# A change to a kernel

A Trainium2 kernel in raw Bass. Each change is traced through the code before it is run; then its result is given, and at the end why.

## The inputs

The reference program's inputs, by name, type and shape:

~~~text
x: float32 [8, 256, 1024]
itok_B_0_2: int32 [8]
itok_B_0_23: int32 [8]
L0_cond_W: float32 [1024, 1024]
L0_cond_lora_A: float32 [5, 1024, 32]
L0_cond_lora_B_w: float32 [1024, 32]
L1_cond_W: float32 [1024, 1024]
L1_cond_b: float32 [1024]
L1_cond_lora_As: float32 [32, 1024, 16]
L1_cond_lora_Bs: float32 [32, 16, 1024]
~~~

## The kernel

This version passes the check below. Parts that the changes do not touch are left out, as marked.

~~~python
from contextlib import ExitStack
import concourse.bass as bass
from concourse import mybir
F32 = mybir.dt.float32
F32R = mybir.dt.float32r
I32 = mybir.dt.int32
ALU = mybir.AluOpType
COPY = mybir.ActivationFunctionType.Copy
P = 128
LORA0_SCALE = 16 / 32
LORA1_SCALE = 32 / 16
def two_layer_lora_kernel(nc, x, label0, slot1, w0, a0, b0w, w1, bias, a1, b1, out):
    B, S, D = x.shape
    NL, _, R0 = a0.shape
    NS, _, R1 = a1.shape
    KT = D // P
    ST = S // P
    CH = S
    PAIRS = D // CH
    G1 = B * R1
    NC = D + G1
    BLK = NC // 3
    H = D // 2
    UB = 48
    ONE = UB
    assert (S, D, R0, R1, B) == (256, 1024, 32, 16, 8)
    base = (nc.sbuf_base + 31) // 32 * 32
    HK = KT // 2
    V_HI, V_LO = 0, KT * NC * 4
    R_HI, R_LO = 2 * KT * NC * 4, 3 * KT * NC * 4
    LHS_HI = 4 * KT * NC * 4
    GR = P // 32
    RUN = CH // GR
    SLOT = KT * CH * 4
    LHS_LO = LHS_HI + 2 * SLOT
    RAW = LHS_LO + 2 * SLOT
    B0_ST = RAW + 2 * SLOT
    B0_RAW = B0_ST + KT * P * 4
    EYE = B0_RAW + KT * R0 * 4
    U_SUM = EYE + P * 4
    P_HI = U_SUM + 3 * S * 4
    P_LO = P_HI + D * 4
    Y = P_LO + D * 4
    SMALL = Y + 4 * H * 4
    OP = HK * H * 4
    def at(name, shape, dt, offset):
        size = 4
        for n in shape[1:]:
            size *= n
        assert base + offset + size <= nc.sbuf_usable_end
        return nc.alloc_sbuf_tensor_at(name, shape, dt, offset=base + offset)
    v_hi = at("v_hi", [P, KT, NC], F32R, V_HI)
    v_lo = at("v_lo", [P, KT, NC], F32R, V_LO)
    eye = at("eye", [P, P], F32, EYE)
    index = at("index", [1, 2 * B], I32, SMALL)
    index_f = at("index_f", [1, 2 * B], F32, SMALL + 64)
    index_wrap = at("index_wrap", [1, 2 * B], F32, SMALL + 128)
    index_ok = at("index_ok", [1, 2 * B], I32, SMALL + 192)
    b0a1 = at("b0a1", [R0, R1], F32, SMALL + 256)
    b0a1_all = at("b0a1_all", [R0, G1], F32, SMALL + 320)
    w1_raw = at("w1_raw", [P, KT, KT, P], F32, V_LO)
    a1_raw = at("a1_raw", [P, KT, B, R1], F32, V_LO + KT * D * 4)
    r_hi = at("r_hi", [P, KT, NC], F32R, R_HI)
    r_lo = at("r_lo", [P, KT, NC], F32R, R_LO)
    lhs_hi = at("lhs_hi", [P, 2, KT, CH], F32R, LHS_HI)
    lhs_lo = at("lhs_lo", [P, 2, KT, CH], F32R, LHS_LO)
    raw = at("raw", [P, 2, KT * CH], F32, RAW)
    b0_st = at("b0_st", [P, KT, P], F32R, B0_ST)
    b0_raw = at("b0_raw", [P, KT, R0], F32, B0_RAW)
# ... lines 70 to 94 left out
    with ExitStack() as ctx:
        bank = [ctx.enter_context(nc.psum_tensor(f"bank{n}", [P, 512], F32)) for n in range(8)]
        def sem(name):
            return ctx.enter_context(nc.semaphore(name))
        index_in = sem("index_in")
        b0_in = sem("b0_in")
        w1_first_in = sem("w1_first_in")
        w1_in = [sem(f"w1_in{k}") for k in range(KT)]
        w0_in = [sem(f"w0_in{g}") for g in range(4)]
        a1_in = sem("a1_in")
        raw_in = [sem(f"raw_in{s}") for s in range(2)]
        bias_in = sem("bias_in")
        a0_in = sem("a0_in")
        b1_in = sem("b1_in")
        y_out = [sem(f"y_out{n}") for n in range(4)]
        index_steps = sem("index_steps")
        eye_steps = sem("eye_steps")
        b0_zero = sem("b0_zero")
        b0_hi_made = sem("b0_hi_made")
        b0_lo_made = sem("b0_lo_made")
        w1_eyed = sem("w1_eyed")
        w0_eyed = sem("w0_eyed")
        w1_turned = sem("w1_turned")
        r_hi_made = sem("r_hi_made")
        r_lo_made = sem("r_lo_made")
        w0_hi_made = sem("w0_hi_made")
        w0_lo_made = sem("w0_lo_made")
        v_done = sem("v_done")
        v_hi_made = sem("v_hi_made")
        v_lo_made = sem("v_lo_made")
# ... lines 125 to 164 left out
        z_made = sem("z_made")
        z2_made = sem("z2_made")
        c_done = [sem(f"c_done{n}") for n in range(4)]
        c_made = [sem(f"c_made{n}") for n in range(4)]
        block = ctx.enter_context(nc.Block())
        V_ORDER = [(0, 0), (0, 1), (1, 0), (1, 1), (0, 2), (1, 2)]
        V_BANK = {(e, c): bank[3 * e + c] for e, c in V_ORDER}
        Q_BANK = [bank[3], bank[4], bank[2]]
        BANK_A, BANK_B, BANK_C, BANK_D, BANK_E, U_BANK = bank[:6]
        TURN_BANK = [bank[6], bank[7]]
        V_ALL = 6 * PAIRS
        C11, C12, C21, C22 = range(4)
        def quarter(t, g):
            return t[:, 0, HK * (g % 2):HK * (g % 2) + HK, P * (g // 2):P * (g // 2) + P]
        def v_part(t, r, c, kk):
            k = HK * r + 2 * kk
            return t[:, k:k + 2, H * c:H * c + H]
        @block.sync
        def _(sp):
            w1_v = w1.rearrange("(t p) k -> p t k", p=P)
            w0_v = w0.rearrange("(t p) (g c q) -> p t g c q", p=P, g=GR, c=PAIRS)
            raw_w0 = raw[:, :, :].rearrange("p s (t g q) -> p s t g q", t=KT, g=GR)
            sp.dma_start(w1_raw[:, 0, 0:HK, :], w1_v[:, 0:HK, 0:P]).then_inc(w1_first_in, 16)
            sp.dma_start(w1_raw[:, 0, HK:KT, :], w1_v[:, HK:KT, 0:P]).then_inc(w1_in[0], 16)
            for k in range(KT):
                if k:
                    sp.dma_start(w1_raw[:, k, :, :], w1_v[:, :, P * k:P * k + P]).then_inc(w1_in[k], 16)
                if k % 2 == 0:
                    for t in (k, k + 1):
                        sp.dma_start(raw_w0[:, 0, t, :, :], w0_v[:, t, :, 0, :]).then_inc(w0_in[k // 2], 16)
                if k == 1:
                    sp.dma_start(index[0:1, 0:B], label0.rearrange("(o b) -> o b", o=1)).then_inc(index_in, 16)
                    sp.dma_start(index[0:1, B:2 * B], slot1.rearrange("(o b) -> o b", o=1)).then_inc(index_in, 16)
            def load_w0(c):
                for g in range(GR):
                    sp.dma_start(raw_w0[:, c % 2, :, g, :], w0_v[:, :, g, c, :]).then_inc(raw_in[c % 2], 16)
            sp.wait_ge(index_steps, 4)
            for b in range(B):
                which = sp.value_load(index_ok[0:1, B + b:B + b + 1], min_val=0, max_val=NS - 1)
                src = a1[bass.DynSlice(which, 1), :, :].rearrange("o (t p) r -> p (o t) r", p=P)
                sp.dma_start(a1_raw[:, :, b, :], src).then_inc(a1_in, 16)
            load_w0(1)
            sp.dma_start(b0_raw[:, :, :], b0w.rearrange("(t p) r -> p t r", p=P)).then_inc(b0_in, 16)
            for c in range(2, PAIRS):
                sp.wait_ge(w0_lo_made, 4 * (c - 1))
                load_w0(c)
            def load_x(b):
                for g in range(GR):
                    src = x[bass.DynSlice(b, 1), :, CH * g:CH * g + CH].rearrange("o (sb sl) i -> sl (o sb) i", sl=32)
                    sp.dma_start(raw[32 * g:32 * g + 32, 0, :].rearrange("p (sb i) -> p sb i", i=CH),
                                 src).then_inc(raw_in[0], 16)
            def load_a0(b):
                lab = sp.value_load(index_ok[0:1, bass.DynSlice(b, 1)], min_val=0, max_val=NL - 1)
                for g in range(GR):
                    src = a0[bass.DynSlice(lab, 1), CH * g:CH * g + CH, :].rearrange(
                        "o (c r e) k -> r (o c) (e k)", c=PAIRS, e=2)
                    sp.dma_start(a0_raw[32 * g:32 * g + 32, :, :].rearrange("p (c e) k -> p c (e k)", e=2),
                                 src).then_inc(a0_in, 16)
            def load_b1(b):
                which = sp.value_load(index_ok[0:1, bass.DynSlice(b + B, 1)], min_val=0, max_val=NS - 1)
                src = b1[bass.DynSlice(which, 1), :, :].rearrange("o r n -> (o r) n")
                sp.dma_start(b1_raw[96:96 + R1, :], src).then_inc(b1_in, 16)
            sp.wait_ge(b0_lo_made, 1)
            load_a0(0)
            sp.wait_ge(b1_zeroed, 1)
            sp.dma_start(b1_raw[96 + R1:97 + R1, :], bias.rearrange("(o n) -> o n", o=1)).then_inc(bias_in, 16)
            load_b1(0)
            sp.wait_ge(w0_lo_made, 12)
            load_x(0)
            sp.wait_ge(x_turned, 4)
            load_x(1)
            def store(b, n):
                sp.wait_ge(c_made[n], b + 1)
                dst = out[bass.DynSlice(b, 1), P * (n // 2):P * (n // 2) + P, H * (n % 2):H * (n % 2) + H]
                sp.dma_start(dst.rearrange("o p n -> (o p) n"), y[:, n, :]).then_inc(y_out[n], 16)
            def next_adapters(b):
                sp.wait_ge(ac_a0l_made, b + 1)
                load_a0(b + 1)
                sp.wait_ge(b1_lo_made, b + 1)
                load_b1(b + 1)
            def next_x(b):
                sp.wait_ge(xt_made, 4 * b + 4)
                load_x(b + 2)
            def batch(b):
                next_adapters(b)
                next_x(b)
                for n in (C11, C22, C12, C21):
                    store(b, n)
# ... lines 253 to 263 left out
            for n in range(4):
                sp.wait_ge(y_out[n], 16 * B)
        @block.gpsimd
        def _(pool):
            nc.gpsimd.memset(eye[:, :], 0.0).then_inc(eye_steps, 1)
            pool.wait_ge(eye_steps, 1)
            nc.gpsimd.affine_select(out=eye[:, :], in_=eye[:, :], compare_op=ALU.not_equal, fill=1.0, base=0,
                                    pattern=[[-1, P]], channel_multiplier=1).then_inc(eye_steps, 1)
            pool.wait_ge(eye_steps, 2)
            raw_kgq = raw[:, :, :].rearrange("p s (t g q) -> p s t g q", t=KT, g=GR)
            for k in range(KT):
                pool.wait_ge(w1_in[k] if k else w1_first_in, 16)
                nc.gpsimd.tensor_tensor(w1_raw[:, k, k, :], w1_raw[:, k, k, :], eye[:, :],
                                        ALU.add).then_inc(w1_eyed, 1)
                if k % 2 == 0:
                    g = k // 2
                    pool.wait_ge(w0_in[g], 32)
                    nc.gpsimd.tensor_tensor(raw_kgq[:, 0, k, g, :], raw_kgq[:, 0, k, g, :], eye[:, 0:RUN],
                                            ALU.add).then_inc(w0_eyed, 1)
                if k == 0:
                    nc.gpsimd.memset(b0_st[:, :, :].bitcast(F32), 0.0).then_inc(b0_zero, 1)
            pool.wait_ge(w1_eyed, KT)
            nc.gpsimd.memset(b1_raw[96:128, :], 0.0).then_inc(b1_zeroed, 1)
            pool.wait_ge(b1_zeroed, 1)
            for c in range(1, PAIRS):
                pool.wait_ge(raw_in[c % 2], 64 * (1 + (c == 3)))
                for g in range(GR):
                    there = raw_kgq[:, c % 2, 2 * g + c // 2, g, :]
                    half = RUN * (c % 2)
                    nc.gpsimd.tensor_tensor(there, there, eye[:, half:half + RUN], ALU.add).then_inc(w0_eyed, 1)
            def difference(step, total, new, old, kk, made):
                if step:
                    pool.wait_ge(made, 3 * kk + step)
                one, part, op = ((v_part(v_hi, *new, kk).bitcast(F32), v_part(v_hi, *old, kk), ALU.subtract),
                                 (total, v_part(v_lo, *old, kk), ALU.subtract),
                                 (total, v_part(v_lo, *new, kk), ALU.add))[step]
                nc.gpsimd.tensor_tensor(total, one, part.bitcast(F32), op).then_inc(made, 1)
            def t1_step(n):
                kk, step = divmod(n, 3)
                pool.wait_ge(v_lo_made, 12)
                difference(step, t1_sum[:, 2 * kk:2 * kk + 2, :], (0, 1), (0, 0), kk, t1_steps)
            def t3_step(n):
                kk, step = divmod(n, 3)
                pool.wait_ge(v_lo_made, 18 + 6 * kk)
                difference(step, t3_sum[kk][:, :, :], (1, 1), (0, 1), kk, t3_steps)
            for n in range(6):
# ... lines 310 to 312 left out
            def adapter_columns(b):
                cols = bass.DynSlice(b * R1 + D, R1)
                nc.gpsimd.tensor_copy(ac[:, :, R0:UB], v_hi[:, :, cols].bitcast(F32)).then_inc(ac_c_made, 1)
                nc.gpsimd.tensor_copy(ac[:, :, 64 + R0:64 + UB], v_lo[:, :, cols].bitcast(F32)).then_inc(ac_c_made, 1)
            def b0a1_columns(b):
                nc.gpsimd.tensor_copy(b0a1[:, :], b0a1_all[:, bass.DynSlice(b * R1, R1)]).then_inc(ac_c_made, 1)
            def sums(b):
                def total(j, one, other, op):
                    nc.gpsimd.tensor_tensor(s_sum[:, j, :, :], one, other, op).then_inc(s_sum_made, 1)
                pool.wait_ge(xt_made, 4 * b)
                total(0, xt[:, 2, :, :], xt[:, 3, :, :], ALU.add)
                pool.wait_ge(s_sum_made, 4 * b - 3)
                total(1, s_sum[:, 0, :, :], xt[:, 0, :, :], ALU.subtract)
                total(2, xt[:, 0, :, :], xt[:, 2, :, :], ALU.subtract)
                pool.wait_ge(s_sum_made, 4 * b - 2)
                total(3, xt[:, 1, :, :], s_sum[:, 1, :, :], ALU.subtract)
            pool.wait_ge(v_done, V_ALL)
            for n in range(3, 6):
                t3_step(n)
            pool.wait_ge(q_done, 3)
            nc.gpsimd.memset(ac[:, :, :].bitcast(F32), 0.0).then_inc(ac_zeroed, 1)
            pool.wait_ge(v_lo_made, V_ALL)
            pool.wait_ge(ac_zeroed, 1)
            adapter_columns(0)
            pool.wait_ge(ac_c_made, 2)
            nc.gpsimd.memset(u_st[32:64, :].bitcast(F32), 1.0).then_inc(u_zeroed, 1)
            pool.wait_ge(u_zeroed, 1)
            nc.gpsimd.memset(u_st[96:128, :].bitcast(F32), 0.0).then_inc(u_zeroed, 1)
            pool.wait_ge(u_zeroed, 2)
            pool.wait_ge(q_made, 3)
            nc.gpsimd.tensor_copy(b0a1_all[:, :], q[:, D:NC]).then_inc(b0a1_all_made, 1)
            pool.wait_ge(b0a1_all_made, 1)
            b0a1_columns(0)
# ... lines 346 to 352 left out
            def batch(b):
                pool.wait_ge(u_done, b + 1)
                adapter_columns(b + 1)
                pool.wait_ge(corr_done, b + 1)
                b0a1_columns(b + 1)
                for j in range(4):
                    pool.wait_ge(s_lo_made[j], b)
                sums(b + 1)
            with pool.Fori(1, B - 1) as b:
                batch(b)
        @block.scalar
        def _(act):
            def copy(out_ap, in_ap, made, scale=1.0):
                nc.scalar.activation(out_ap, in_ap, COPY, scale=scale).then_inc(made, 1)
            def w0_hi(c, g):
                act.wait_ge(w0_eyed, 4 * c + g + 1 if c == 0 else 4 * c + 4)
                copy(lhs_hi[:, c % 2, 2 * g:2 * g + 2, :].rearrange("p t (e i) -> p t e i", e=2),
                     raw[:, c % 2, 2 * CH * g:2 * CH * g + 2 * CH].rearrange("p (t i e) -> p t e i", t=2, e=2),
                     w0_hi_made)
            for k in range(KT):
                for h in range(2):
                    act.wait_ge(w1_turned, 2 * k + h + 1)
                    copy(r_hi[:, k, H * h:H * h + H], TURN_BANK[h][:, :], r_hi_made)
                if k % 2 == 0:
                    act.wait_ge(w0_in[k // 2], 32)
                    w0_hi(0, k // 2)
            act.wait_ge(a1_in, 16 * B)
            copy(r_hi[:, :, D:NC], a1_raw[:, :, :, :].rearrange("p t b r -> p t (b r)"), r_hi_made, LORA1_SCALE)
            act.wait_ge(b0_in, 16)
            act.wait_ge(b0_zero, 1)
            copy(b0_st[:, :, 0:R0], b0_raw[:, :, :], b0_hi_made)
            act.wait_ge(raw_in[1], 64)
            for g in range(4):
                w0_hi(1, g)
            for n in range(V_ALL):
                e, c = V_ORDER[n % 6]
                it = 2 * (n // 6) + e
                act.wait_ge(v_done, n + 1)
                copy(v_hi[:, it, BLK * c:BLK * c + BLK], V_BANK[e, c][:, 0:BLK], v_hi_made)
                if n % 6 == 5 and n // 6 + 2 < PAIRS:
                    pair = n // 6 + 2
                    act.wait_ge(raw_in[pair % 2], 64 * (1 + pair % 2))
                    for g in range(4):
                        w0_hi(pair, g)
# ... lines 397 to 401 left out
            def t_high(j, kk, total):
                copy(t_hi[:, j, 2 * kk:2 * kk + 2, :], total, t_hi_made[j])
            def a0_high(b):
                act.wait_ge(a0_in, 64 * b + 64)
                copy(ac[:, :, 0:R0], a0_raw[:, :, :], ac_a0h_made)
            def b1_high(b):
                act.wait_ge(b1_in, 16 * b + 16)
                copy(p_hi[32:64, :], b1_raw[96:128, :], b1_hi_made)
                copy(p_hi[96:128, :], b1_raw[96:128, :], b1_hi_made)
            def a_high(b, g):
                act.wait_ge(xt_made, 4 * b - 3 + g)
                copy(quarter(lhs_hi, g), xt[:, g, :, :], a_hi_made[g])
            def s_high(b, j):
                act.wait_ge(s_sum_made, 4 * b - 3 + j)
                copy(s_hi[:, j, :, :], s_sum[:, j, :, :], s_hi_made[j])
# ... lines 417 to 496 left out
        def _(dve):
            def tt(out_ap, one, other, op, made):
                nc.vector.tensor_tensor(out_ap, one, other, op).then_inc(made, 1)
            def w0_lo(c, g):
                dve.wait_ge(w0_hi_made, 4 * c + g + 1)
                part = lhs_lo[:, c % 2, 2 * g:2 * g + 2, :].rearrange("p t (e i) -> p t e i", e=2)
                hi = lhs_hi[:, c % 2, 2 * g:2 * g + 2, :].rearrange("p t (e i) -> p t e i", e=2).bitcast(F32)
                tt(part, raw[:, c % 2, 2 * CH * g:2 * CH * g + 2 * CH].rearrange("p (t i e) -> p t e i", t=2, e=2),
                   hi, ALU.subtract, w0_lo_made)
            def adapter_numbers():
                dve.wait_ge(index_in, 32)
                nc.vector.tensor_copy(index_f[:, :], index[:, :]).then_inc(index_steps, 1)
                dve.wait_ge(index_steps, 1)
                for n, (lo, hi) in ((NL, (0, B)), (NS, (B, 2 * B))):
                    last = nc.vector.tensor_scalar(index_wrap[:, lo:hi], index_f[:, lo:hi], 0.0, float(n),
                                                   ALU.is_lt, ALU.mult)
                last.then_inc(index_steps, 1)
                dve.wait_ge(index_steps, 2)
                tt(index_f[:, :], index_f[:, :], index_wrap[:, :], ALU.add, index_steps)
                dve.wait_ge(index_steps, 3)
                for n, (lo, hi) in ((NL, (0, B)), (NS, (B, 2 * B))):
                    last = nc.vector.tensor_scalar(index_ok[:, lo:hi], index_f[:, lo:hi], 0.0, float(n - 1),
                                                   ALU.max, ALU.min)
                last.then_inc(index_steps, 1)
            for k in range(KT):
                for h in range(2):
                    dve.wait_ge(r_hi_made, 2 * k + h + 1)
                    tt(r_lo[:, k, H * h:H * h + H], TURN_BANK[h][:, :], r_hi[:, k, H * h:H * h + H].bitcast(F32),
                       ALU.subtract, r_lo_made)
                if k % 2 == 0:
                    w0_lo(0, k // 2)
                if k == 0:
                    adapter_numbers()
            dve.wait_ge(r_hi_made, 2 * KT + 1)
            nc.vector.scalar_tensor_tensor(out=r_lo[:, :, D:NC],
                                           in0=a1_raw[:, :, :, :].rearrange("p t b r -> p t (b r)"),
                                           scalar=LORA1_SCALE, in1=r_hi[:, :, D:NC].bitcast(F32),
                                           op0=ALU.mult, op1=ALU.subtract).then_inc(r_lo_made, 1)
            dve.wait_ge(b0_hi_made, 1)
            tt(b0_st[:, :, 64:64 + R0], b0_raw[:, :, :], b0_st[:, :, 0:R0].bitcast(F32), ALU.subtract, b0_lo_made)
            for g in range(4):
                w0_lo(1, g)
            def turn_x(g, turned, made):
                rows = raw[:, 0, D * (g // 2):D * (g // 2) + D].rearrange("p (sb c r e) -> p sb c e r", sb=GR, c=PAIRS,
                                                                       e=2)
                for half in range(2):
                    c = 2 * (g % 2) + half
                    last = nc.vector.transpose(
                        turned[:, 2 * half:2 * half + 2, :].rearrange("p e (sb s) -> p sb e s", sb=GR).bitcast(I32),
                        rows[:, :, c, :, :].bitcast(I32))
                last.then_inc(made, 1)
            def t2_step(n):
                kk, step = divmod(n, 2)
                total = t2_sum[:, 2 * kk:2 * kk + 2, :]
                if step == 0:
                    dve.wait_ge(t1_steps, 3 * kk + 3)
                    dve.wait_ge(v_lo_made, 18 + 6 * kk)
                    tt(total, v_part(v_hi, 1, 1, kk).bitcast(F32), t1_sum[:, 2 * kk:2 * kk + 2, :], ALU.subtract,
                       t2_steps)
                else:
                    dve.wait_ge(t2_steps, 2 * kk + 1)
                    tt(total, total, v_part(v_lo, 1, 1, kk).bitcast(F32), ALU.add, t2_steps)
            def t4_step(n):
                kk, step = divmod(n, 2)
                total = t4_sum[:, 2 * kk:2 * kk + 2, :]
                if step == 0:
                    dve.wait_ge(t2_steps, 2 * kk + 2)
                    tt(total, v_part(v_hi, 1, 0, kk).bitcast(F32), t2_sum[:, 2 * kk:2 * kk + 2, :], ALU.subtract,
                       t4_steps)
                else:
                    dve.wait_ge(t4_steps, 2 * kk + 1)
                    tt(total, total, v_part(v_lo, 1, 0, kk).bitcast(F32), ALU.add, t4_steps)
            for n in range(V_ALL):
                e, c = V_ORDER[n % 6]
                it = 2 * (n // 6) + e
                dve.wait_ge(v_hi_made, n + 1)
                v_block = v_hi[:, it, BLK * c:BLK * c + BLK].bitcast(F32)
                tt(v_lo[:, it, BLK * c:BLK * c + BLK], V_BANK[e, c][:, 0:BLK], v_block, ALU.subtract, v_lo_made)
                if n == 19 or n == 20:
                    t2_step(n - 19)
# ... lines 577 to 591 left out
            def t_low(j, kk, total):
                dve.wait_ge(t_hi_made[j], kk + 1)
                tt(t_lo[:, j, 2 * kk:2 * kk + 2, :], total, t_hi[:, j, 2 * kk:2 * kk + 2, :].bitcast(F32),
                   ALU.subtract, t_lo_made[j])
            def a0_low(b):
                dve.wait_ge(ac_a0h_made, b + 1)
                tt(ac[:, :, 64:64 + R0], a0_raw[:, :, :], ac[:, :, 0:R0].bitcast(F32), ALU.subtract, ac_a0l_made)
            def b1_low(b):
                dve.wait_ge(b1_hi_made, 2 * b + 2)
                tt(p_lo[32:64, :], b1_raw[96:128, :], p_hi[96:128, :].bitcast(F32), ALU.subtract, b1_lo_made)
            def a_low(b, g):
                dve.wait_ge(a_hi_made[g], b + 1)
                tt(quarter(lhs_lo, g), xt[:, g, :, :], quarter(lhs_hi, g).bitcast(F32), ALU.subtract, a_lo_made[g])
            def s_low(b, j):
                dve.wait_ge(s_hi_made[j], b)
                tt(s_lo[:, j, :, :], s_sum[:, j, :, :], s_hi[:, j, :, :].bitcast(F32), ALU.subtract, s_lo_made[j])
            def turn_next(b, quarters):
                dve.wait_ge(raw_in[0], 64 * b + 128)
                for g in quarters:
                    dve.wait_ge(a_lo_made[g], b)
                    turn_x(g, xt[:, g, :, :], xt_made)
            def u_total(b):
                dve.wait_ge(u_part_made, b + 1)
                tt(u_sum[:, :], U_BANK[0:64, 0:S], u_part[:, :], ALU.add, u_sum_made)
            def h_and_low(b):
                dve.wait_ge(corr_done, b + 1)
                tt(u_sum[32:UB, :], BANK_E[32:UB, 0:S], u_sum[32:UB, :], ALU.add, h_made)
                dve.wait_ge(u_hi_made, b + 1)
                tt(u_st[64:64 + UB, :], u_sum[0:UB, :], u_st[0:UB, :].bitcast(F32), ALU.subtract, u_lo_made)
# ... lines 621 to 624 left out
            for c in range(3):
                dve.wait_ge(q_part_made, c + 1)
                nc.vector.scalar_tensor_tensor(out=q[:, BLK * c:BLK * c + BLK], in0=Q_BANK[c][0:R0, 0:BLK],
                                               scalar=LORA0_SCALE, in1=q_part[:, BLK * c:BLK * c + BLK],
                                               op0=ALU.mult, op1=ALU.add).then_inc(q_made, 1)
            a0_low(0)
            turn_next(1, range(2))
# ... lines 632 to 654 left out
            dve.wait_ge(c_done[C22], 1)
            nc.vector.tensor_copy(y[:, C22, :], BANK_D[:, :]).then_inc(c_made[C22], 1)
            a_low(1, 2)
            def batch(b, final):
# ... lines 659 to 687 left out
                def quarter_out(n, ps, other):
                    dve.wait_ge(c_done[n], b + 1)
                    dve.wait_ge(y_out[n], 16 * b)
                    tt(y[:, n, :], ps[:, :], other[:, :], ALU.add, c_made[n])
# ... lines 692 to 703 left out
        def _(pe):
            def mm(ps, lhsT, rhs, start, stop, more=False):
                return nc.tensor.matmul(ps, lhsT, rhs, start=start, stop=stop, skip_group_check=more)
            def chunk_products(parts, slot, cols, k, rhs_cols):
                hi = lhs_hi[:, slot, k, cols]
                lo = lhs_lo[:, slot, k, cols]
                for ps, rc in zip(parts, rhs_cols):
                    mm(ps, hi, r_hi[:, k, rc], k == 0, False)
                    mm(ps, hi, r_lo[:, k, rc], False, False)
                return [mm(ps, lo, r_hi[:, k, rc], False, k == KT - 1) for ps, rc in zip(parts, rhs_cols)]
            def warm_up(turns):
                for n in range(turns):
                    nc.tensor.transpose(bank[5][:, P * (n % 4):P * (n % 4) + P], eye[:, :], eye[:, :])
            def turn_w1(k):
                for h in range(2):
                    pe.wait_ge(w1_first_in if k == 0 and h == 0 else w1_in[k], 16)
                    if k:
                        pe.wait_ge(r_lo_made, 2 * k - 1 + h)
                    for tile in sorted(range(HK * h, HK * h + HK), key=lambda o: o == k):
                        if tile == k:
                            pe.wait_ge(w1_eyed, k + 1)
                        n = tile - HK * h
                        last = nc.tensor.transpose(TURN_BANK[h][:, P * n:P * n + P], w1_raw[:, k, tile, :],
                                                   eye[:, :])
                    last.then_inc(w1_turned, 1)
            blk = [slice(BLK * c, BLK * c + BLK) for c in range(3)]
            pair_cols = [slice(P * e, P * e + P) for e in range(2)]
            pe.wait_ge(eye_steps, 2)
            warm_up(9)
            turn_w1(0)
            warm_up(4)
            for k in range(KT):
                if k < KT - 1:
                    turn_w1(k + 1)
                pe.wait_ge(r_lo_made, 2 * k + 2)
                pe.wait_ge(w0_lo_made, k // 2 + 1)
                for e in range(2):
                    done = chunk_products([V_BANK[e, c][:, 0:BLK] for c in range(2)], 0, pair_cols[e], k, blk[:2])
                    if k == KT - 1:
                        for d in done:
                            d.then_inc(v_done, 1)
            pe.wait_ge(r_lo_made, 2 * KT + 1)
            for e in range(2):
                for k in range(KT):
                    done = chunk_products([V_BANK[e, 2][:, 0:BLK]], 0, pair_cols[e], k, blk[2:])
                done[0].then_inc(v_done, 1)
            for pair in range(1, PAIRS):
                pe.wait_ge(w0_lo_made, 4 * pair + 4)
                for cs, e in (((0, 1), 0), ((0, 1), 1), ((2,), 0), ((2,), 1)):
                    pe.wait_ge(v_lo_made, 6 * (pair - 1) + V_ORDER.index((e, cs[-1])) + 1)
                    for k in range(KT):
                        done = chunk_products([V_BANK[e, c][:, 0:BLK] for c in cs], pair % 2, pair_cols[e], k,
                                              [blk[c] for c in cs])
                    for d in done:
                        d.then_inc(v_done, 1)
            pe.wait_ge(b0_lo_made, 1)
            for c in range(3):
                pe.wait_ge(v_lo_made, 6 * (PAIRS - 1) + (3, 4, 5)[c])
                for k in range(KT):
                    mm(Q_BANK[c][:, 0:BLK], b0_st[:, k, :], r_hi[:, k, blk[c]], k == 0, False)
                    last = mm(Q_BANK[c][:, 0:BLK], b0_st[:, k, :], r_lo[:, k, blk[c]], False, k == KT - 1)
                last.then_inc(q_done, 1)
            halves = [slice(0, H), slice(H, D)]
            def u_product():
                for k in range(KT):
                    mm(U_BANK[:, 0:S], ac[:, k, :], lhs_hi[:, 0, k, :], k == 0, False)
                    done = mm(U_BANK[:, 0:S], ac[:, k, :], lhs_lo[:, 0, k, :], False, k == KT - 1)
                done.then_inc(u_done, 1)
            def corr():
                mm(BANK_E[32:UB, 0:S], b0a1[:, :], u_sum[0:R0, :], True, True).then_inc(corr_done, 1)
            def low_rank(ps, t, h, done, start=False, on_top=False):
                rows = slice(P * t, P * t + P)
                mm(ps[:, :], u_st[0:64, rows], p_lo[0:64, halves[h]], start, False, on_top)
                mm(ps[:, :], u_st[:, rows], p_hi[:, halves[h]], False, True, on_top).then_inc(done, 1)
            def plain(t, ks):
                for k in ks:
                    hi = lhs_hi[:, 0, k, P * t:P * t + P]
                    lo = lhs_lo[:, 0, k, P * t:P * t + P]
                    for h in range(2):
                        mm(bank[2 * t + h][:, :], hi, v_hi[:, k, halves[h]], k == 0, False)
                        mm(bank[2 * t + h][:, :], hi, v_lo[:, k, halves[h]], False, False)
                    for h in range(2):
                        mm(bank[2 * t + h][:, :], lo, v_hi[:, k, halves[h]], False, False)
            for g in range(4):
                pe.wait_ge(a_lo_made[g], 1)
            pe.wait_ge(v_lo_made, V_ALL - 6)
            plain(0, range(0, 6))
            pe.wait_ge(v_lo_made, V_ALL)
            plain(0, range(6, 8))
            pe.wait_ge(ac_a0l_made, 1)
# ... lines 794 to 807 left out
            for h in range(2):
                low_rank(bank[2 + h], 1, h, c_done[2 + h])
            def product(ps, left, right, start, done=None):
                for k in range(HK):
                    (a_h, a_l), (b_h, b_l) = left(k), right(k)
                    mm(ps[:, :], a_h, b_h, start and k == 0, False, not start)
                    mm(ps[:, :], a_h, b_l, False, False, not start)
                    last = mm(ps[:, :], a_l, b_h, False, k == HK - 1, not start)
                if done is not None:
                    last.then_inc(done, 1)
            def a_of(g):
                def left(k):
                    kt, rows = HK * (g % 2) + k, slice(P * (g // 2), P * (g // 2) + P)
                    return lhs_hi[:, 0, kt, rows], lhs_lo[:, 0, kt, rows]
                return left
            def s_of(j):
                return lambda k: (s_hi[:, j - 1, k, :], s_lo[:, j - 1, k, :])
            def b_of(r, c):
                return lambda k: (v_hi[:, HK * r + k, halves[c]], v_lo[:, HK * r + k, halves[c]])
            def t_of(j):
                return lambda k: (t_hi[:, j - 1, k, :], t_lo[:, j - 1, k, :])
# ... lines 829 to 876 left out
_INS = ["x", "itok_B_0_2", "itok_B_0_23", "L0_cond_W", "L0_cond_lora_A", "L0_cond_lora_B_w",
        "L1_cond_W", "L1_cond_b", "L1_cond_lora_As", "L1_cond_lora_Bs"]
def kernel(**inputs):
# ... lines 880 to 886 left out
    for name in _INS:
        a = _np.ascontiguousarray(inputs[name])
        arrays[f"in_{name}"] = a
        args.append(nc.dram_tensor(f"in_{name}", a.shape, _mybir.dt.from_np(a.dtype), kind="ExternalInput").ap())
    out = nc.dram_tensor("out", inputs["x"].shape, _mybir.dt.float32, kind="ExternalOutput").ap()
# ... lines 892 to 895 left out
~~~

## The check

Each version is built for the chip and then run in the instruction-level simulator with its race detector on. The run must end, and the outputs must be finite and agree with the reference within bounds. A version can fail by a data race, a semaphore race, a deadlock, NaN or inf, wrong values, a read of memory that it has not written, or a refusal by the build. The simulator fills memory that was never written with NaN and refuses most reads of bytes that still belong to an earlier tile.

## Change 1, to the kernel above

~~~diff
--- before.py
+++ after.py
@@ -58,7 +58,10 @@
     index_ok = at("index_ok", [1, 2 * B], I32, SMALL + 192)
     b0a1 = at("b0a1", [R0, R1], F32, SMALL + 256)
     b0a1_all = at("b0a1_all", [R0, G1], F32, SMALL + 320)
-    w1_raw = at("w1_raw", [P, KT, KT, P], F32, V_LO)
+    w1_raw = at("w1_raw", [P, D // 32, CH], F32, V_LO)
+    w1_flat = at("w1_flat", [P, KT * NC], F32, V_LO)
+    eye_w1 = at("eye_w1", [P, KT, 32], F32, P_HI)
+    eye_w0 = at("eye_w0", [P, PAIRS, KT, RUN], F32, Y)
     a1_raw = at("a1_raw", [P, KT, B, R1], F32, V_LO + KT * D * 4)
     r_hi = at("r_hi", [P, KT, NC], F32R, R_HI)
     r_lo = at("r_lo", [P, KT, NC], F32R, R_LO)
@@ -98,8 +101,7 @@
             return ctx.enter_context(nc.semaphore(name))
         index_in = sem("index_in")
         b0_in = sem("b0_in")
-        w1_first_in = sem("w1_first_in")
-        w1_in = [sem(f"w1_in{k}") for k in range(KT)]
+        w1_in = [sem(f"w1_in{c}") for c in range(3)]
         w0_in = [sem(f"w0_in{g}") for g in range(4)]
         a1_in = sem("a1_in")
         raw_in = [sem(f"raw_in{s}") for s in range(2)]
@@ -112,6 +114,8 @@
         b0_zero = sem("b0_zero")
         b0_hi_made = sem("b0_hi_made")
         b0_lo_made = sem("b0_lo_made")
+        eye_w1_steps = sem("eye_w1_steps")
+        eye_w0_steps = sem("eye_w0_steps")
         w1_eyed = sem("w1_eyed")
         w0_eyed = sem("w0_eyed")
         w1_turned = sem("w1_turned")
@@ -168,11 +172,19 @@
         c_made = [sem(f"c_made{n}") for n in range(4)]
         block = ctx.enter_context(nc.Block())
         V_ORDER = [(0, 0), (0, 1), (1, 0), (1, 1), (0, 2), (1, 2)]
+        V_FIRST = [(0, 0), (1, 0), (0, 1), (1, 1), (0, 2), (1, 2)]
         V_BANK = {(e, c): bank[3 * e + c] for e, c in V_ORDER}
         Q_BANK = [bank[3], bank[4], bank[2]]
         BANK_A, BANK_B, BANK_C, BANK_D, BANK_E, U_BANK = bank[:6]
         TURN_BANK = [bank[6], bank[7]]
         V_ALL = 6 * PAIRS
+        R_ORDER = [(c, k) for c in range(3) for k in range(KT)]
+        R_COLS = [slice(BLK * c, min(BLK * c + BLK, D)) for c in range(3)]
+        A1_MADE = 2 * KT + 1
+        def r_count(c, k):
+            return KT * c + k + 1 + (c == 2)
+        def v_place(n):
+            return V_FIRST[n] if n < 6 else V_ORDER[n % 6]
         C11, C12, C21, C22 = range(4)
         def quarter(t, g):
             return t[:, 0, HK * (g % 2):HK * (g % 2) + HK, P * (g // 2):P * (g // 2) + P]
@@ -181,30 +193,35 @@
             return t[:, k:k + 2, H * c:H * c + H]
         @block.sync
         def _(sp):
-            w1_v = w1.rearrange("(t p) k -> p t k", p=P)
-            w0_v = w0.rearrange("(t p) (g c q) -> p t g c q", p=P, g=GR, c=PAIRS)
+            w0_v = w0.rearrange("(p t) (g c q) -> p t g c q", t=KT, g=GR, c=PAIRS)
             raw_w0 = raw[:, :, :].rearrange("p s (t g q) -> p s t g q", t=KT, g=GR)
-            sp.dma_start(w1_raw[:, 0, 0:HK, :], w1_v[:, 0:HK, 0:P]).then_inc(w1_first_in, 16)
-            sp.dma_start(w1_raw[:, 0, HK:KT, :], w1_v[:, HK:KT, 0:P]).then_inc(w1_in[0], 16)
-            for k in range(KT):
-                if k:
-                    sp.dma_start(w1_raw[:, k, :, :], w1_v[:, :, P * k:P * k + P]).then_inc(w1_in[k], 16)
-                if k % 2 == 0:
-                    for t in (k, k + 1):
-                        sp.dma_start(raw_w0[:, 0, t, :, :], w0_v[:, t, :, 0, :]).then_inc(w0_in[k // 2], 16)
-                if k == 1:
-                    sp.dma_start(index[0:1, 0:B], label0.rearrange("(o b) -> o b", o=1)).then_inc(index_in, 16)
-                    sp.dma_start(index[0:1, B:2 * B], slot1.rearrange("(o b) -> o b", o=1)).then_inc(index_in, 16)
+            def load_w0_part(k):
+                for t in (2 * k, 2 * k + 1):
+                    sp.dma_start(raw_w0[:, 0, t, :, :], w0_v[:, t, :, 0, :]).then_inc(w0_in[k], 16)
             def load_w0(c):
                 for g in range(GR):
                     sp.dma_start(raw_w0[:, c % 2, :, g, :], w0_v[:, :, g, c, :]).then_inc(raw_in[c % 2], 16)
+            def load_w1(c):
+                rows = R_COLS[c]
+                for g in range(GR):
+                    src = w1[rows, CH * g:CH * g + CH].rearrange("(ob ol) i -> ol ob i", ol=32)
+                    sp.dma_start(w1_raw[32 * g:32 * g + 32, rows.start // 32:rows.stop // 32, :],
+                                 src).then_inc(w1_in[c], 16)
+            load_w0_part(0)
+            load_w1(0)
+            sp.dma_start(index[0:1, 0:B], label0.rearrange("(o b) -> o b", o=1)).then_inc(index_in, 16)
+            sp.dma_start(index[0:1, B:2 * B], slot1.rearrange("(o b) -> o b", o=1)).then_inc(index_in, 16)
+            for k in range(1, 4):
+                load_w0_part(k)
+            load_w1(1)
             sp.wait_ge(index_steps, 4)
             for b in range(B):
                 which = sp.value_load(index_ok[0:1, B + b:B + b + 1], min_val=0, max_val=NS - 1)
-                src = a1[bass.DynSlice(which, 1), :, :].rearrange("o (t p) r -> p (o t) r", p=P)
+                src = a1[bass.DynSlice(which, 1), :, :].rearrange("o (p t) r -> p (o t) r", p=P)
                 sp.dma_start(a1_raw[:, :, b, :], src).then_inc(a1_in, 16)
+            load_w1(2)
             load_w0(1)
-            sp.dma_start(b0_raw[:, :, :], b0w.rearrange("(t p) r -> p t r", p=P)).then_inc(b0_in, 16)
+            sp.dma_start(b0_raw[:, :, :], b0w.rearrange("(p t) r -> p t r", p=P)).then_inc(b0_in, 16)
             for c in range(2, PAIRS):
                 sp.wait_ge(w0_lo_made, 4 * (c - 1))
                 load_w0(c)
@@ -270,27 +287,70 @@
             nc.gpsimd.affine_select(out=eye[:, :], in_=eye[:, :], compare_op=ALU.not_equal, fill=1.0, base=0,
                                     pattern=[[-1, P]], channel_multiplier=1).then_inc(eye_steps, 1)
             pool.wait_ge(eye_steps, 2)
+            nc.gpsimd.memset(eye_w1[:, :, :], 0.0).then_inc(eye_w1_steps, 1)
+            for g in range(GR):
+                pool.wait_ge(eye_w1_steps, g + 1)
+                nc.gpsimd.affine_select(out=eye_w1[:, :, :], in_=eye_w1[:, :, :], compare_op=ALU.not_equal, fill=1.0,
+                                        base=-32 * g, pattern=[[0, KT], [-1, 32]],
+                                        channel_multiplier=1).then_inc(eye_w1_steps, 1)
+            def make_eye_w0(c):
+                there = eye_w0[:, c, :, :]
+                nc.gpsimd.memset(there, 0.0).then_inc(eye_w0_steps, 1)
+                for g in range(GR):
+                    pool.wait_ge(eye_w0_steps, 5 * c + g + 1)
+                    nc.gpsimd.affine_select(out=there, in_=there, compare_op=ALU.not_equal, fill=1.0,
+                                            base=-(CH * g + RUN * c), pattern=[[1, KT], [-1, RUN]],
+                                            channel_multiplier=KT).then_inc(eye_w0_steps, 1)
             raw_kgq = raw[:, :, :].rearrange("p s (t g q) -> p s t g q", t=KT, g=GR)
-            for k in range(KT):
-                pool.wait_ge(w1_in[k] if k else w1_first_in, 16)
-                nc.gpsimd.tensor_tensor(w1_raw[:, k, k, :], w1_raw[:, k, k, :], eye[:, :],
-                                        ALU.add).then_inc(w1_eyed, 1)
-                if k % 2 == 0:
-                    g = k // 2
-                    pool.wait_ge(w0_in[g], 32)
-                    nc.gpsimd.tensor_tensor(raw_kgq[:, 0, k, g, :], raw_kgq[:, 0, k, g, :], eye[:, 0:RUN],
-                                            ALU.add).then_inc(w0_eyed, 1)
+            def add_eye_w0(c, tiles, count):
+                for g in range(GR):
+                    if count + g:
+                        pool.wait_ge(w0_eyed, count + g)
+                    rows = slice(32 * g, 32 * g + 32)
+                    there = raw_kgq[rows, c % 2, tiles, g, :]
+                    nc.gpsimd.tensor_tensor(there, there, eye_w0[rows, c, tiles, :], ALU.add).then_inc(w0_eyed, 1)
+            def add_eye_w1(c, parts):
+                pool.wait_ge(w1_in[c], 64)
+                for n, (g, first, last) in parts:
+                    if n:
+                        pool.wait_ge(w1_eyed, n)
+                    rows = slice(32 * g, 32 * g + 32)
+                    start = D * 2 * g + (CH + 32) * first
+                    there = w1_flat[rows, start:start + (CH + 32) * (last - first)].rearrange(
+                        "p (k w) -> p k w", w=CH + 32)[:, :, 0:32]
+                    nc.gpsimd.tensor_tensor(there, there, eye_w1[rows, first:last, :], ALU.add).then_inc(w1_eyed, 1)
+            def w0_lo_pool(k):
+                pool.wait_ge(w0_hi_made, k + 1)
+                nc.gpsimd.tensor_tensor(lhs_lo[:, 0, 2 * k:2 * k + 2, :].rearrange("p t (e i) -> p t e i", e=2),
+                                        raw[:, 0, 2 * CH * k:2 * CH * k + 2 * CH].rearrange("p (t i e) -> p t e i",
+                                                                                            t=2, e=2),
+                                        lhs_hi[:, 0, 2 * k:2 * k + 2, :].rearrange("p t (e i) -> p t e i",
+                                                                                   e=2).bitcast(F32),
+                                        ALU.subtract).then_inc(w0_lo_made, 1)
+            make_eye_w0(0)
+            pool.wait_ge(eye_w0_steps, 5)
+            for k in range(4):
+                pool.wait_ge(w0_in[k], 32)
+                add_eye_w0(0, slice(2 * k, 2 * k + 2), 4 * k)
                 if k == 0:
-                    nc.gpsimd.memset(b0_st[:, :, :].bitcast(F32), 0.0).then_inc(b0_zero, 1)
-            pool.wait_ge(w1_eyed, KT)
+                    pool.wait_ge(eye_w1_steps, 5)
+                    add_eye_w1(0, [(0, (0, 0, 8)), (1, (1, 0, 4))])
+                pool.wait_ge(w0_eyed, 4 * k + 4)
+                w0_lo_pool(k)
+            pool.wait_ge(w0_lo_made, 4)
+            add_eye_w1(1, [(2, (1, 4, 8)), (3, (2, 0, 8))])
+            add_eye_w1(2, [(4, (3, 0, 8))])
+            pool.wait_ge(w1_eyed, 5)
+            nc.gpsimd.memset(b0_st[:, :, :].bitcast(F32), 0.0).then_inc(b0_zero, 1)
+            pool.wait_ge(b0_zero, 1)
             nc.gpsimd.memset(b1_raw[96:128, :], 0.0).then_inc(b1_zeroed, 1)
             pool.wait_ge(b1_zeroed, 1)
             for c in range(1, PAIRS):
+                make_eye_w0(c)
+                pool.wait_ge(eye_w0_steps, 5 * c + 5)
                 pool.wait_ge(raw_in[c % 2], 64 * (1 + (c == 3)))
-                for g in range(GR):
-                    there = raw_kgq[:, c % 2, 2 * g + c // 2, g, :]
-                    half = RUN * (c % 2)
-                    nc.gpsimd.tensor_tensor(there, there, eye[:, half:half + RUN], ALU.add).then_inc(w0_eyed, 1)
+                add_eye_w0(c, slice(0, KT), 12 + 4 * c)
+            pool.wait_ge(w0_eyed, 28)
             def difference(step, total, new, old, kk, made):
                 if step:
                     pool.wait_ge(made, 3 * kk + step)
@@ -365,19 +425,21 @@
             def copy(out_ap, in_ap, made, scale=1.0):
                 nc.scalar.activation(out_ap, in_ap, COPY, scale=scale).then_inc(made, 1)
             def w0_hi(c, g):
-                act.wait_ge(w0_eyed, 4 * c + g + 1 if c == 0 else 4 * c + 4)
+                act.wait_ge(w0_eyed, 4 * g + 4 if c == 0 else 4 * c + 16)
                 copy(lhs_hi[:, c % 2, 2 * g:2 * g + 2, :].rearrange("p t (e i) -> p t e i", e=2),
                      raw[:, c % 2, 2 * CH * g:2 * CH * g + 2 * CH].rearrange("p (t i e) -> p t e i", t=2, e=2),
                      w0_hi_made)
-            for k in range(KT):
-                for h in range(2):
-                    act.wait_ge(w1_turned, 2 * k + h + 1)
-                    copy(r_hi[:, k, H * h:H * h + H], TURN_BANK[h][:, :], r_hi_made)
-                if k % 2 == 0:
+            for n, (c, k) in enumerate(R_ORDER):
+                if c == 0 and k % 2 == 0:
                     act.wait_ge(w0_in[k // 2], 32)
                     w0_hi(0, k // 2)
-            act.wait_ge(a1_in, 16 * B)
-            copy(r_hi[:, :, D:NC], a1_raw[:, :, :, :].rearrange("p t b r -> p t (b r)"), r_hi_made, LORA1_SCALE)
+                if n == 2 * KT:
+                    act.wait_ge(a1_in, 16 * B)
+                    copy(r_hi[:, :, D:NC], a1_raw[:, :, :, :].rearrange("p t b r -> p t (b r)"), r_hi_made,
+                         LORA1_SCALE)
+                act.wait_ge(w1_turned, n + 1)
+                cols = R_COLS[c]
+                copy(r_hi[:, k, cols], TURN_BANK[n % 2][:, 0:cols.stop - cols.start], r_hi_made)
             act.wait_ge(b0_in, 16)
             act.wait_ge(b0_zero, 1)
             copy(b0_st[:, :, 0:R0], b0_raw[:, :, :], b0_hi_made)
@@ -385,7 +447,7 @@
             for g in range(4):
                 w0_hi(1, g)
             for n in range(V_ALL):
-                e, c = V_ORDER[n % 6]
+                e, c = v_place(n)
                 it = 2 * (n // 6) + e
                 act.wait_ge(v_done, n + 1)
                 copy(v_hi[:, it, BLK * c:BLK * c + BLK], V_BANK[e, c][:, 0:BLK], v_hi_made)
@@ -518,20 +580,35 @@
                     last = nc.vector.tensor_scalar(index_ok[:, lo:hi], index_f[:, lo:hi], 0.0, float(n - 1),
                                                    ALU.max, ALU.min)
                 last.then_inc(index_steps, 1)
-            for k in range(KT):
-                for h in range(2):
-                    dve.wait_ge(r_hi_made, 2 * k + h + 1)
-                    tt(r_lo[:, k, H * h:H * h + H], TURN_BANK[h][:, :], r_hi[:, k, H * h:H * h + H].bitcast(F32),
-                       ALU.subtract, r_lo_made)
-                if k % 2 == 0:
-                    w0_lo(0, k // 2)
+            def turn_w1(n):
+                c, k = R_ORDER[n]
+                cols = R_COLS[c]
                 if k == 0:
+                    dve.wait_ge(w1_in[c], 64)
+                    dve.wait_ge(w1_eyed, (2, 4, 5)[c])
+                if n >= 2:
+                    dve.wait_ge(r_lo_made, r_count(*R_ORDER[n - 2]))
+                src = w1_raw[:, cols.start // 32:cols.stop // 32, :].rearrange("p ob (r k) -> p k ob r", k=KT)[:, k]
+                nc.vector.transpose(
+                    TURN_BANK[n % 2][:, 0:cols.stop - cols.start].rearrange("p (ob ol) -> p ob ol",
+                                                                            ol=32).bitcast(I32),
+                    src.bitcast(I32)).then_inc(w1_turned, 1)
+            turn_w1(0)
+            for n, (c, k) in enumerate(R_ORDER):
+                if n == 2 * KT:
+                    dve.wait_ge(r_hi_made, A1_MADE)
+                    nc.vector.scalar_tensor_tensor(out=r_lo[:, :, D:NC],
+                                                   in0=a1_raw[:, :, :, :].rearrange("p t b r -> p t (b r)"),
+                                                   scalar=LORA1_SCALE, in1=r_hi[:, :, D:NC].bitcast(F32),
+                                                   op0=ALU.mult, op1=ALU.subtract).then_inc(r_lo_made, 1)
+                if n + 1 < len(R_ORDER):
+                    turn_w1(n + 1)
+                dve.wait_ge(r_hi_made, r_count(c, k))
+                cols = R_COLS[c]
+                tt(r_lo[:, k, cols], TURN_BANK[n % 2][:, 0:cols.stop - cols.start], r_hi[:, k, cols].bitcast(F32),
+                   ALU.subtract, r_lo_made)
+                if n == KT - 1:
                     adapter_numbers()
-            dve.wait_ge(r_hi_made, 2 * KT + 1)
-            nc.vector.scalar_tensor_tensor(out=r_lo[:, :, D:NC],
-                                           in0=a1_raw[:, :, :, :].rearrange("p t b r -> p t (b r)"),
-                                           scalar=LORA1_SCALE, in1=r_hi[:, :, D:NC].bitcast(F32),
-                                           op0=ALU.mult, op1=ALU.subtract).then_inc(r_lo_made, 1)
             dve.wait_ge(b0_hi_made, 1)
             tt(b0_st[:, :, 64:64 + R0], b0_raw[:, :, :], b0_st[:, :, 0:R0].bitcast(F32), ALU.subtract, b0_lo_made)
             for g in range(4):
@@ -567,7 +644,7 @@
                     dve.wait_ge(t4_steps, 2 * kk + 1)
                     tt(total, total, v_part(v_lo, 1, 0, kk).bitcast(F32), ALU.add, t4_steps)
             for n in range(V_ALL):
-                e, c = V_ORDER[n % 6]
+                e, c = v_place(n)
                 it = 2 * (n // 6) + e
                 dve.wait_ge(v_hi_made, n + 1)
                 v_block = v_hi[:, it, BLK * c:BLK * c + BLK].bitcast(F32)
@@ -714,43 +791,26 @@
             def warm_up(turns):
                 for n in range(turns):
                     nc.tensor.transpose(bank[5][:, P * (n % 4):P * (n % 4) + P], eye[:, :], eye[:, :])
-            def turn_w1(k):
-                for h in range(2):
-                    pe.wait_ge(w1_first_in if k == 0 and h == 0 else w1_in[k], 16)
-                    if k:
-                        pe.wait_ge(r_lo_made, 2 * k - 1 + h)
-                    for tile in sorted(range(HK * h, HK * h + HK), key=lambda o: o == k):
-                        if tile == k:
-                            pe.wait_ge(w1_eyed, k + 1)
-                        n = tile - HK * h
-                        last = nc.tensor.transpose(TURN_BANK[h][:, P * n:P * n + P], w1_raw[:, k, tile, :],
-                                                   eye[:, :])
-                    last.then_inc(w1_turned, 1)
             blk = [slice(BLK * c, BLK * c + BLK) for c in range(3)]
             pair_cols = [slice(P * e, P * e + P) for e in range(2)]
             pe.wait_ge(eye_steps, 2)
-            warm_up(9)
-            turn_w1(0)
-            warm_up(4)
-            for k in range(KT):
-                if k < KT - 1:
-                    turn_w1(k + 1)
-                pe.wait_ge(r_lo_made, 2 * k + 2)
-                pe.wait_ge(w0_lo_made, k // 2 + 1)
-                for e in range(2):
-                    done = chunk_products([V_BANK[e, c][:, 0:BLK] for c in range(2)], 0, pair_cols[e], k, blk[:2])
-                    if k == KT - 1:
-                        for d in done:
-                            d.then_inc(v_done, 1)
-            pe.wait_ge(r_lo_made, 2 * KT + 1)
-            for e in range(2):
+            warm_up(40)
+            for c in range(3):
+                if c == 2:
+                    pe.wait_ge(r_lo_made, A1_MADE)
                 for k in range(KT):
-                    done = chunk_products([V_BANK[e, 2][:, 0:BLK]], 0, pair_cols[e], k, blk[2:])
-                done[0].then_inc(v_done, 1)
+                    pe.wait_ge(r_lo_made, r_count(c, k))
+                    if c == 0 and k % 2 == 0:
+                        pe.wait_ge(w0_lo_made, k // 2 + 1)
+                    for e in range(2):
+                        done = chunk_products([V_BANK[e, c][:, 0:BLK]], 0, pair_cols[e], k, blk[c:c + 1])
+                        if k == KT - 1:
+                            done[0].then_inc(v_done, 1)
             for pair in range(1, PAIRS):
                 pe.wait_ge(w0_lo_made, 4 * pair + 4)
                 for cs, e in (((0, 1), 0), ((0, 1), 1), ((2,), 0), ((2,), 1)):
-                    pe.wait_ge(v_lo_made, 6 * (pair - 1) + V_ORDER.index((e, cs[-1])) + 1)
+                    before = V_FIRST if pair == 1 else V_ORDER
+                    pe.wait_ge(v_lo_made, 6 * (pair - 1) + max(before.index((e, c)) for c in cs) + 1)
                     for k in range(KT):
                         done = chunk_products([V_BANK[e, c][:, 0:BLK] for c in cs], pair % 2, pair_cols[e], k,
                                               [blk[c] for c in cs])
~~~

### Trace

**Step 1. The hunks in order.**
- Buffers: `w1_raw` becomes [128, 32, 256] at V_LO. New names are `w1_flat` (V_LO), `eye_w1` (P_HI) and `eye_w0` (Y).
- Semaphores: `w1_first_in` goes, `w1_in` shrinks to three, `eye_w1_steps` and `eye_w0_steps` are new.
- Tables: `V_FIRST`, `R_ORDER`, `R_COLS`, `A1_MADE`, `r_count`, `v_place`.
- sync: w0, a1 and b0 rows are viewed as `(p t)`; w1 is loaded by rows in three chunks.
- gpsimd: identity masks are built, diagonals are added per quadrant, `w0_lo_pool` is new.
- scalar: new waits and order for `w0_hi`, `r_hi`, `v_hi`.
- vector: w1 is turned by `nc.vector.transpose` into banks 6 and 7; r_lo and v_lo are reordered.
- tensor: w1 transposes go, `warm_up(40)`, block-by-block first pair.

**Step 2. Space.** `w1_raw` is 32·256·4 = 32768 bytes, ending where `a1_raw` starts. `w1_flat` is 36864 bytes, exactly v_lo's size. `eye_w1` is 8·32·4 = 1024 bytes in P_HI's 4096. `eye_w0` is 4·8·64·4 = 8192 bytes, exactly Y's 4·512·4. No end moves.

**Step 3. Does the contraction index still agree?** w0 puts row j = 8p+t at partition p, tile t. a1 and b0w use `(p t)` too. For w1, partition 32g+ol, block ob holds `w1[32ob+ol, 256g+i]`. The source view `"p ob (r k) -> p k ob r"` picks i = 8r+k, and a 32×32 block transpose puts it at partition 32g+r, column 32ob+ol. That is j = 256g+8r+k = 8(32g+r)+k, so r[p, k, o] = w1[o, 8p+k]. All four operands share j.

**Step 4. Is the a1 view legal?** `"o (p t) r -> p (o t) r"` merges o with t although o's stride is not 8 times t's. `load_a0` merges `(o c)` on a slice where c·stride is 8192 and o's is 32768, so a size-1 dim merges regardless of stride. Closed.

**Step 5. w1's diagonal.** It sits at ob = 8g+m, i = 32m+ol, flat 2048g+288m+ol. `start = D * 2 * g + (CH + 32) * first` with step 288 and `0:32` gives that. `eye_w1` is 1 where p−32g = column, correct in quadrant g. For g=1, first=4, start is 3200 = 12·256+128, block 12, the first of chunk 1. For g=3 the slice ends at 8448, past w1, but the last element kept is 6144+7·288+31 = 8191. a1_raw starts at 8192, so its DMA does not meet this access. Chunks need counts 2, 4, 5, as `(2, 4, 5)[c]` says.

**Step 6. w0's diagonal.** Row 8p+t equals column 256g+64c+q. `base=-(CH * g + RUN * c)`, multiplier 8, pattern +t −q gives this zero. Rows 32g to 32g+31 meet only their own g, and the add takes group g. Shapes are [32, 2, 64], later [32, 8, 64], on both sides. `eye_w0_steps` waits are 5c+1 to 5c+4 and then 5c+5, so each in-place select follows the one before. The Trainium skill's GPSIMD page warns that consecutive Pool instructions are no barrier between cores; each dependent pair here has a wait.

**Step 7. Counts of `w0_eyed` and `w0_lo_made`.** c=0 adds 16, each later c adds 4: 20, 24, 28. The scalar waits are 4g+4 and 4c+16, and Pool's `12 + 4 * c` is 16, 20, 24 before each round. `w0_lo_made` now has two writers. Can a DVE increment meet a wait meant for Pool? DVE's `w0_lo(1, g)` needs `w0_hi_made` of 5, which needs `w0_eyed` of 20, which Pool reaches only after `pool.wait_ge(w0_lo_made, 4)`. The first four are therefore always Pool's. SP's wait for 4 before `load_w0(2)` covers both readers of raw slot 0, since `w0_lo_pool` waits for `w0_hi_made`.

**Step 8. Pool's new subtraction.** All operands are SBUF, three free dims, the same views DVE used before. The F32R output has a precedent in Pool's copies into `ac`, whose memset needs `.bitcast(F32)`.

**Step 9. r's ring of two banks.** n=0: turn 0 writes bank 6, turn 1 writes bank 7, ACT copies bank 6 at `w1_turned` 1, DVE subtracts at `r_hi_made` 1. n=1: turn 2 needs `r_lo_made` 1, which covers both readers of bank 6. Middle trip n=16: ACT does a1 first, so r_hi_made goes 16, 17, 18. `r_count(2, 0)` = 18 and `A1_MADE` = 17. DVE's a1 op makes r_lo_made 17, turn 17 asks for `r_count(1, 7)` = 16, then r_lo reaches 18. Last n=23 gives 25. ACT reads one bank while DVE writes the other, so no two engines share a bank. PE stays in banks 0 to 5.

**Step 10. The transpose into PSUM.** The output is I32; the Trainium skill's PSUM page allows VectorE to write 4-byte dtypes there. Its transpose table lists SBUF as the target of VectorE's path, a small remaining doubt. `turn_x` already uses strided block views through I32. At most 384 columns fit one 512-column bank.

**Step 11. Deadlock.** DVE stops in turn 8 (n=7) for `w1_eyed` 4 before `adapter_numbers`. Pool reaches that after `w0_lo_made` 4, needing `w0_hi(0,3)`, which ACT issues at n=6 after copy 5. Those need turns up to 5 only, and `load_w1(1)` is issued ahead of SP's index wait. Then DVE finishes the index, SP loads a1 and chunk 2, Pool makes 5, and turn 16 goes on. ACT's wait on `a1_in` 128 at n=16 is met by eight DMAs. `b0_zero` follows `w1_eyed` 5. Chain closed.

**Step 12. First pair on PE.** v_done fires as (0,0),(1,0),(0,1),(1,1),(0,2),(1,2), which is `V_FIRST`, and ACT and DVE follow `v_place`. Pair 1 waits: e=0 max(0,2)+1 = 3, e=1 gives 4, then 5 and 6. Block 2 waits for 17 and then `r_count`, so the a1 columns exist. Warm-up fills bank 5, and V_BANK[1,2] begins with `start` true.

**Step 13. Reused bytes.** v_lo overwrites w1_raw only after DVE has waited for `r_hi_made` 25, which implies every turn finished; a1_raw's bytes fall in v_lo's row 7, written at n ≥ 20. `b1_high` writes `p_hi` after b1_in, behind `b1_zeroed`, behind `w1_eyed` 5. Y's mask has its last read covered by `pool.wait_ge(w0_eyed, 28)`. Other tensors placed over P_HI or Y would be in lines 70 to 94, which are left out.

**Step 14. Weighing.** No fault was found in indices, counts or order. The riskiest new access is DVE's rewriting of a turn bank, closed by `dve.wait_ge(r_lo_made, r_count(*R_ORDER[n - 2]))`. What remains open is unseen aliasing over Y and the transpose's target. The forecast is that it passes.

Verdict before the run: it passes the check (chance of passing: 82 in 100).

### Result

The version read memory that it had not written, or went out of bounds.

~~~text
RuntimeError: Attempt to read data for sbuf tensor w1_flat_59 (id: 16) accessed memory that's potentially conflicting with
  - w1_raw_58 (line 51, 
~~~

## Trying a fix

The message, cut after "line 51", the allocation line in `at`, says that a read through `w1_flat` met bytes held by `w1_raw`. Both are allocated at V_LO, but `load_w1` writes only `w1_raw`. Pool's first `add_eye_w1` then reads `w1_flat`, a separate tensor that nobody had written. Change 1 set this off by adding that name for the diagonal; steps 2 and 5 checked sizes and addresses, not ownership. The repair must reach the same elements through `w1_raw`. Merely flattening it fails for g=3, where the slice 6144 to 8448 passes 8192. Starting 256 elements earlier for g above 0, and keeping window columns 256 to 287, selects the same diagonal and ends at 8192. No other printed read uses an unwritten alias.

~~~diff
--- before.py
+++ after.py
@@ -60,5 +60,4 @@
     b0a1_all = at("b0a1_all", [R0, G1], F32, SMALL + 320)
     w1_raw = at("w1_raw", [P, D // 32, CH], F32, V_LO)
-    w1_flat = at("w1_flat", [P, KT * NC], F32, V_LO)
     eye_w1 = at("eye_w1", [P, KT, 32], F32, P_HI)
     eye_w0 = at("eye_w0", [P, PAIRS, KT, RUN], F32, Y)
@@ -316,7 +315,9 @@
                         pool.wait_ge(w1_eyed, n)
                     rows = slice(32 * g, 32 * g + 32)
-                    start = D * 2 * g + (CH + 32) * first
-                    there = w1_flat[rows, start:start + (CH + 32) * (last - first)].rearrange(
-                        "p (k w) -> p k w", w=CH + 32)[:, :, 0:32]
+                    lead = CH if g else 0
+                    start = D * 2 * g + (CH + 32) * first - lead
+                    flat = w1_raw[rows, :, :].rearrange("p ob i -> p (ob i)")
+                    there = flat[:, start:start + (CH + 32) * (last - first)].rearrange(
+                        "p (k w) -> p k w", w=CH + 32)[:, :, lead:lead + 32]
                     nc.gpsimd.tensor_tensor(there, there, eye_w1[rows, first:last, :], ALU.add).then_inc(w1_eyed, 1)
             def w0_lo_pool(k):
~~~

The DMA, Pool's add and the DVE transpose now all name `w1_raw`, so the read meets its own tensor's bytes. The five accesses keep their elements, shapes and `w1_eyed` counts; the slices start at 0, 1792, 2944, 3840 and 5888, all inside 8192. No space is added. The first fault stopped the run early, so the transpose into PSUM and any unseen alias over P_HI or Y remain untested; these are the main risk. Chance of passing: 79 in 100.

The patched version failed with a data race.

~~~text
RaceCondition: Serialization hazard (Pool instruction with Q7 core 0 reading SBUF partitions 32-47 then Pool instruction with Q7 core 2 reading SBUF partitions 32-47): the earlier instruction is Pool instruction #23 and engine Pool is only synchronized with Pool instructions through #22 when the current instruction issues; two Q7 cores both reading, or both writing, the same 16 SBUF partitions at the same time can corrupt data and hang the Pool engine (seen on trn2 hardware). Make the Pool engine wait for the earlier instruction's completion before it issues the current one.
Earlier instruction:
I-596 :  PL TensorTensor wait:S[w1_eyed]>=1 out=[dt.float32@w1_raw_58_set+264192:[[8192, 32], [288, 4], [1, 32]]] in=[dt.float32@w1_raw_58_set+264192:[[8192, 32], [288, 4], [1, 32]], dt.float32@eye_w1_59_set+8192:[[256, 32], [1, 128]]] op=AluOpType.add  update:S[w1_eyed]++1
Current instruction:
[cut]
~~~

### A second try, on top of the first

The run shows the first fault gone; one that it hid now appears. The earlier instruction is Pool's g=1 add in `add_eye_w1(0, ...)`: its `w1_raw` offset 264192 is 32·8192 + 2048. Starting at partition 32, it puts core 0 on partitions 32-47. The current instruction is cut, but in code order it is `w0_lo_pool(0)`, which starts at partition 0 and puts core 2 there. Its waits cover `w0_eyed` 4 and `w0_hi_made` 1, not `w1_eyed` 2. Change 1's per-quadrant adds set this off. The repair must wait for that add before the full-width subtraction. The same slip stands where `make_eye_w0(c)` for c of 2 and 3 follows the g=3 add with no wait, putting core 6 on partitions 96-111; it needs `w0_eyed` at 12 + 4c.

~~~diff
--- before.py
+++ after.py
@@ -337,4 +337,5 @@
                     pool.wait_ge(eye_w1_steps, 5)
                     add_eye_w1(0, [(0, (0, 0, 8)), (1, (1, 0, 4))])
+                    pool.wait_ge(w1_eyed, 2)
                 pool.wait_ge(w0_eyed, 4 * k + 4)
                 w0_lo_pool(k)
@@ -348,4 +349,5 @@
             pool.wait_ge(b1_zeroed, 1)
             for c in range(1, PAIRS):
+                pool.wait_ge(w0_eyed, 12 + 4 * c)
                 make_eye_w0(c)
                 pool.wait_ge(eye_w0_steps, 5 * c + 5)
~~~

Each full-width Pool instruction now issues after the last quadrant add: `w1_eyed` 2 in the first trip, `w0_eyed` 16, 20 and 24 before the three masks, and the printed wait for 28 afterwards. Pool itself makes those counts with adds already issued, so the waits add no cycle and change no totals. Quadrant adds between themselves use different partitions or wait already. The untested vector transpose into PSUM and left-out aliases over P_HI or Y remain the risk. Chance of passing: 77 in 100.

The patched version passed the check.

The run confirms both patches together; it was simulated, not run on a chip. Neither hunk of the second was tested alone; the message fits the place of the first hunk, and the need for the other is read from the code. The patch cures the core hazard and keeps the whole change. It gives up the overlap of `w0_lo_pool(0)` with the g=1 diagonal add, and of the later masks with the g=3 adds before them. At c = 1 the new wait adds no order, since `w0_eyed` 16 was already awaited. The printed code shows no further place to mend.

## Why change 1 failed

The first rule is in the check's own text: the simulator "refuses most reads of bytes that still belong to an earlier tile". Before the change, the diagonal was added through `w1_raw`, the name the DMA had filled. Only the checker objects here: the offset is shared, `pool.wait_ge(w1_in[c], 64)` orders the loads before the add, and the addresses are the right diagonal, so this read would not harm a chip (not run).

The second rule is of the chip: a Pool compute instruction counts its Q7 cores from its operand's start partition, so two instructions with different starts can put two cores on the same 16 partitions. Where both read, or both write, those partitions, the later must wait even when they share no bytes. Before the change, the diagonal adds all started at partition 0 and kept one core per partition; the `b1_raw` memset, which starts at 96, had waits on both sides.

The trace in hindsight. Steps 2 and 5 went wrong by omission: neither asked under which name the bytes had been written, and step 5 took equal addresses for legal access. Its arithmetic holds. The return trip was missed too: after an add through `w1_flat`, `turn_w1` reads `w1_raw`, a likely further refusal (not run).

Step 6 stopped at "each dependent pair here has a wait". The second fault lies between instructions that need not depend on each other: it took only two start partitions, 16 partitions that both read, and no wait between them. The adds "per quadrant", listed in step 1, called for a check of every passage from a quadrant to full width. Step 7 counted `w0_eyed` and `w0_lo_made` correctly but did not ask what ordered `w0_lo_pool(0)` after the `w1_eyed` adds.

Step 13 treated overlays as a matter of order only. Step 14 looked for aliasing over Y and missed the printed pair, and it cleared the order without asking about Pool's start partitions.

To carry over. When a change gives a second allocated name to an SBUF range so as to read it in another shape, check that each read, under the old name or the new, goes through the name under which its bytes were last written; under this simulator, correct order and addresses are not enough. When a change splits Pool work by start partition, check for a wait wherever the start changes over partitions that both instructions read, or both write, even if they share no data.
